# A change to a kernel

A Trainium2 kernel in Tile for eight cores. Each change is traced through the code before it is run; then its result is given, and at the end why.

## The inputs

From the reference program:

~~~python
kernel_name = 'mk_cond_seq_d2_seqx_r4_335717'
~~~

The reference program's inputs, by name, type and shape, before any split over the cores:

~~~text
x: bfloat16 [4, 512, 256]
cond_2048: bfloat16 [4, 512]
mask_BxSx1_fk1: bfloat16 [4, 512, 1]
mask_BxS_ff1: bfloat16 [4, 512]
L0_cond_ln_w: bfloat16 [256]
L0_cond_ln_b: bfloat16 [256]
L0_cond_Wq: bfloat16 [256, 256]
L0_cond_bq: bfloat16 [256]
L0_cond_Wk: bfloat16 [256, 256]
L0_cond_bk: bfloat16 [256]
L0_cond_Wv: bfloat16 [256, 256]
L0_cond_bv: bfloat16 [256]
L0_cond_W_emb: bfloat16 [512, 512]
L0_cond_b_emb: bfloat16 [512]
L0_cond_ln2_w: bfloat16 [256]
L0_cond_ln2_b: bfloat16 [256]
L0_cond_W_out: bfloat16 [256, 256]
L0_cond_b_out: bfloat16 [256]
L1_cond_norm_w: bfloat16 [256]
L1_cond_norm_b: bfloat16 [256]
L1_cond_q_w: bfloat16 [256, 256]
L1_cond_q_b: bfloat16 [256]
L1_cond_k_w: bfloat16 [256, 256]
L1_cond_k_b: bfloat16 [256]
L1_cond_v_w: bfloat16 [256, 256]
L1_cond_v_b: bfloat16 [256]
L1_cond_emb_w: bfloat16 [512, 512]
L1_cond_emb_b: bfloat16 [512]
L1_cond_sb_norm_w: bfloat16 [256]
L1_cond_sb_norm_b: bfloat16 [256]
L1_cond_out_w: bfloat16 [256, 256]
L1_cond_out_b: bfloat16 [256]
~~~

## The kernel

This version passes the check below.

~~~python
import concourse.bass as bass
from concourse import mybir
from concourse.libnrt import CoreAddress, get_dma_mask_from_physical
from concourse.replica_groups import logical_to_physical_core_id
BF = mybir.dt.bfloat16
F32 = mybir.dt.float32
ACTF = mybir.ActivationFunctionType
ALU = mybir.AluOpType
AX = mybir.AxisListType
PAIR = ("core_a", "core_b")
SHIFT = 40.0
RLO, RHI = 1e-30, 1e20
def input_shard_spec():
    return {
        "x": (PAIR, "hbm", None),
        "cond_2048": (PAIR, None),
        "mask_BxSx1_fk1": (PAIR, "hbm", None),
        "mask_BxS_ff1": (PAIR, "hbm"),
    }
def _phys(arm, rank):
    return logical_to_physical_core_id(arm.logical - arm.logical % 8 + rank, arm.node_id_4)
def _route(arm, rank):
    dst = _phys(arm, rank)
    a = CoreAddress.from_physical(dst)
    mask = get_dma_mask_from_physical(_phys(arm, arm.logical % 8), dst)
    return dict(pid=a.pnc, routing_id=a.rid, dma_engine_mask=mask)
def _to_rank0_total(arm):
    dst = _phys(arm, 0)
    return sum(bin(get_dma_mask_from_physical(_phys(arm, r), dst)).count("1") for r in range(8))
def kernel(tc, ins, outs):
    with tc.sbuf_pool(name="sb", bufs=1) as sb, tc.psum_pool(name="ps", bufs=1) as psp:
        _body(tc, ins, outs[0], sb, psp)
def _body(tc, ins, out, sb, psp):
    nc = tc.nc
    V, S, G, T = nc.vector, nc.scalar, nc.gpsimd, nc.tensor
    ET = mybir.EngineType
    count = [0]
    def sbt(shape, dt, name):
        return sb.tile(shape, dt, name=name, tag=name)
    def ps(bank, shape, dt=F32):
        count[0] += 1
        n = f"p{count[0]}"
        return psp.tile(shape, dt, name=n, tag=n, offset=bank * 2048)
    eb = sbt([128, 2, 4], F32, "eb")
    ap_ = sbt([128, 2, 128], BF, "ap")
    kp = sbt([128, 2, 2, 256], BF, "kp")
    ve = sbt([128, 4, 16, 17], BF, "ve")
    all0 = sbt([128, 8, 256], BF, "all0")
    all1 = sbt([128, 8, 256], BF, "all1")
    def col(name, n=2):
        t = sbt([128, n], BF, "c_" + name)
        nc.sync.dma_start(out=t[:], in_=ins[name].rearrange("(c p) -> p c", p=128))
        return t
    def row(name, n=256):
        t = sbt([128, n], BF, "r_" + name)
        nc.sync.dma_start(out=t[:], in_=ins[name].rearrange("(o n) -> o n", o=1).broadcast_to([128, n]))
        return t
    def wt(name, k=2, n=256):
        t = sbt([128, k, n], BF, "w_" + name)
        nc.sync.dma_start(out=t[:], in_=ins[name].rearrange("(c p) n -> p c n", p=128))
        return t
    x = sbt([128, 2, 256], BF, "x")
    nc.sync.dma_start(out=x[:], in_=ins["x"][0].rearrange("(t p) d -> p t d", p=128))
    lnw0 = col("L0_cond_ln_w")
    lnb0 = col("L0_cond_ln_b")
    cnd = sbt([128, 4], BF, "cnd")
    nc.sync.dma_start(out=cnd[:], in_=ins["cond_2048"][0].rearrange("(c p) -> p c", p=128))
    m0 = ins["mask_BxSx1_fk1"][0].rearrange("t o -> (t o)")
    mkb = sbt([128, 256], BF, "mkb")
    nc.sync.dma_start(out=mkb[:], in_=m0.rearrange("(o n) -> o n", o=1).broadcast_to([128, 256]))
    wk0 = wt("L0_cond_Wk")
    wq0 = wt("L0_cond_Wq")
    bq0 = row("L0_cond_bq")
    wv0 = wt("L0_cond_Wv")
    bv0 = row("L0_cond_bv")
    mkc0 = sbt([128, 2], BF, "mkc0")
    nc.sync.dma_start(out=mkc0[:], in_=m0.rearrange("(t p) -> p t", p=128))
    wemb0 = wt("L0_cond_W_emb", 4, 512)
    bemb0 = col("L0_cond_b_emb", 4)
    bout0 = row("L0_cond_b_out")
    ln2w0 = col("L0_cond_ln2_w")
    ln2b0 = col("L0_cond_ln2_b")
    wout0 = wt("L0_cond_W_out")
    lnw1 = col("L1_cond_norm_w")
    lnb1 = col("L1_cond_norm_b")
    wk1 = wt("L1_cond_k_w")
    wq1 = wt("L1_cond_q_w")
    qb1 = col("L1_cond_q_b")
    wv1 = wt("L1_cond_v_w")
    bv1 = row("L1_cond_v_b")
    mkc1 = sbt([128, 2], BF, "mkc1")
    nc.sync.dma_start(out=mkc1[:], in_=ins["mask_BxS_ff1"][0].rearrange("(t p) -> p t", p=128))
    wemb1 = wt("L1_cond_emb_w", 4, 512)
    bemb1 = row("L1_cond_emb_b", 512)
    ln2w1 = row("L1_cond_sb_norm_w")
    ln2b1 = row("L1_cond_sb_norm_b")
    bout1 = row("L1_cond_out_b")
    wout1 = wt("L1_cond_out_w")
    ident = sbt([128, 128], BF, "ident")
    G.memset(ident[:], 0.0)
    G.affine_select(out=ident[:], in_=ident[:], compare_op=ALU.not_equal, fill=1.0, base=0,
                    pattern=[[-1, 128]], channel_multiplier=1)
    zero = sbt([128, 512], BF, "zero")
    V.memset(zero[:], 0.0)
    ones = sbt([128, 128], BF, "ones")
    V.memset(ones[:], 1.0)
    mhalf = sbt([128, 1], F32, "mhalf")
    V.memset(mhalf[:], -0.5)
    bdm = sbt([128, 128], F32, "bdm")
    V.memset(bdm[:], 0.0)
    ind = sbt([128, 4], BF, "ind")
    V.memset(ind[:], 0.0)
    for j in range(4):
        V.memset(bdm[32 * j:32 * j + 32, 32 * j:32 * j + 32], 1.0)
        V.memset(ind[32 * j:32 * j + 32, j:j + 1], 1.0)
    par = sbt([128, 2], F32, "par")
    for i in range(2):
        V.tensor_reduce(par[:, i:i + 1], ident[:].rearrange("p (a b c) -> p a b c", a=4, b=2)[:, :, i, :],
                        AX.XY, ALU.add)
    cc_cm = tc.collective(replica_groups=[list(range(8))],
                          shared_outs=[eb[:, 1, :], ap_[:], kp[:, 1], ve[:, 2:4], all0[:], all1[:]], sems=6)
    cc = cc_cm.__enter__()
    def exchange(dst, src, sem):
        for arm in tc.SwitchCoreId([ET.Pool], n=128):
            cc.remote_dma(dst, src, remote_sem=cc.sems[sem], **_route(arm, (arm.logical % 8) ^ 1))
        cc.wait_inc(cc.sems[sem], 16, acquire=[dst])
    def warm(bank, k, n=512):
        d = ps(bank, [128, 512])
        for _ in range(k):
            T.matmul(d[:, 0:n], zero[:, 0:128], zero[:, 0:n], start=True, stop=True)
    def tof(eng, c, n, name):
        t = sbt([128, n], F32, name)
        if eng is S:
            S.copy(t[:], c)
        else:
            eng.tensor_copy(t[:], c)
        return t
    class Stats:
        def __init__(self, src, name, pr=slice(0, 128)):
            self.src, self.pr = src, pr
            self.st = sbt([128, 6], F32, name + "st")
            self.mv = sbt([128, 2], F32, name + "mv")
            self.rs = sbt([128, 1], F32, name + "rs")
        def bn(self):
            V.bn_stats(self.st[self.pr], self.src)
            return self
        def aggr(self):
            V.bn_aggr(self.mv[self.pr], self.st[self.pr])
            return self
        def rstd(self):
            V.tensor_scalar(self.mv[self.pr, 1:2], self.mv[self.pr, 1:2], 1e-5, None, ALU.add)
            G.tensor_tensor(self.rs[self.pr], self.mv[self.pr, 1:2], mhalf[self.pr], ALU.pow)
            return self
        def __getitem__(self, i):
            return (self.mv, self.rs)[i][self.pr]
    def stats(src, name):
        return Stats(src, name).bn().aggr().rstd()
    def norm(dst, src, ms):
        V.tensor_scalar(dst, src, ms[0][:, 0:1], ms[1], ALU.subtract, ALU.mult)
    with tc.manual_schedule(engines={ET.PE, ET.Activation, ET.DVE, ET.Pool}):
        warm(7, 9)
        lw0 = tof(S, lnw0[:], 2, "lw0")
        lb0 = tof(S, lnb0[:], 2, "lb0")
        cth = sbt([128, 4], F32, "cth")
        sc = sbt([128, 4], BF, "sc")
        scb = sbt([128, 4, 128], BF, "scb")
        S.activation(cth[:], cnd[:], ACTF.Tanh, scale=0.5)
        mbb = sbt([128, 256], F32, "mbb")
        S.activation(mbb[:], mkb[:], ACTF.Copy, bias=-1e6, scale=1e6)
        def ln_T(srcs, w, b, dst, nm, filler):
            h = sbt([128, 2, 256], BF, nm + "h")
            ms = [stats(srcs[t], f"{nm}{t}") for t in range(2)]
            p = [[ps(2 * t + d, [128, 128], BF) for d in range(2)] for t in range(2)]
            for t in range(2):
                norm(h[:, t, :], srcs[t], ms[t])
                for d in range(2):
                    T.transpose(p[t][d][:], h[:, t, d * 128:(d + 1) * 128], ident[:])
                filler(t)
            for t in range(2):
                tk = slice(t * 128, (t + 1) * 128)
                V.tensor_scalar(dst[:, 0, tk], p[t][0][:], w[:, 0:1], b[:, 0:1], ALU.mult, ALU.add)
                S.activation(dst[:, 1, tk], p[t][1][:], ACTF.Identity, bias=b[:, 1:2], scale=w[:, 1:2])
        x0 = sbt([128, 2, 256], BF, "x0")
        ln_T([x[:, 0, :], x[:, 1, :]], lw0, lb0, x0, "l0", lambda t: warm(7, 1))
        def proj_tok(p, w, xs, t, brow):
            T.matmul(p, ident[:], brow[:], start=True, stop=False)
            for d in range(2):
                T.matmul(p, xs[:, d, t * 128:(t + 1) * 128], w[:, d, :], start=False, stop=d == 1)
        G.tensor_scalar(cth[:], cth[:], 1.0, 0.5, ALU.add, ALU.mult)
        G.tensor_tensor(sc[:], cth[:], cnd[:], ALU.mult)
        mk0 = tof(G, mkc0[:], 2, "mk0")
        G.tensor_copy(scb[:], sc[:].unsqueeze(2).broadcast_to([128, 4, 128]))
        pkT = [ps(4 + c, [128, 256]) for c in range(2)]
        for t in range(2):
            for c in range(2):
                for d in range(2):
                    T.matmul(pkT[c][:, t * 128:(t + 1) * 128], wk0[:, d, c * 128:(c + 1) * 128],
                             x0[:, d, t * 128:(t + 1) * 128], start=d == 0, stop=d == 1)
        pq = [ps(6 + t, [128, 256]) for t in range(2)]
        pv = [ps(t, [128, 256]) for t in range(2)]
        for t in range(2):
            proj_tok(pq[t][:], wq0, x0, t, bq0)
        for t in range(2):
            proj_tok(pv[t][:], wv0, x0, t, bv0)
        kT = sbt([128, 2, 256], F32, "kT")
        kmx = sbt([128, 2], F32, "kmx")
        ekT = sbt([128, 2, 256], BF, "ekT")
        for c in range(2):
            V.tensor_tensor_reduce(kT[:, c, :], pkT[c][:], mbb[:], 1.0, -3e38, ALU.add, ALU.max, kmx[:, c:c + 1])
            V.tensor_scalar(eb[:, 0, c:c + 1], kmx[:, c:c + 1], -1.0, None, ALU.mult)
            S.activation(ekT[:, c, :], kT[:, c, :], ACTF.Exp, bias=eb[:, 0, c:c + 1], scale=1.0,
                         accum_out=eb[:, 0, 2 + c:3 + c])
        exchange(eb[:, 1, :], eb[:, 0, :], 0)
        qmx = sbt([128, 2, 8], F32, "qmx")
        qs = sbt([128, 2, 8, 32], F32, "qs")
        qe = sbt([128, 2, 256], BF, "qe")
        def qsub(t):
            pqt = pq[t][:].rearrange("p (h d) -> p h d", d=32)
            V.tensor_reduce(qmx[:, t, :], pqt, AX.X, ALU.max)
            V.tensor_tensor(qs[:, t], pqt, qmx[:, t, :].unsqueeze(2).broadcast_to([128, 8, 32]), ALU.subtract)
        pke = [ps(2 + c, [128, 2, 128], BF) for c in range(2)]
        ke = sbt([128, 2, 2, 128], BF, "ke")
        vv = sbt([128, 2, 256], BF, "vv")
        for c in range(2):
            for t in range(2):
                T.transpose(pke[c][:, t, :], ekT[:, c, t * 128:(t + 1) * 128], ident[:])
        qsub(0)
        S.activation(vv[:, 0, :], pv[0][:], ACTF.Copy, scale=mk0[:, 0:1])
        V.tensor_copy(ke[:, 0], pke[0][:])
        S.copy(ke[:, 1], pke[1][:])
        S.activation(vv[:, 1, :], pv[1][:], ACTF.Copy, scale=mk0[:, 1:2])
        qsub(1)
        pc0 = ps(5, [128, 4])
        pa = ps(4, [128, 2, 128])
        for g in range(2):
            for t in range(2):
                T.matmul(pa[:, g, :], ke[:, g, t, :], vv[:, t, g * 128:(g + 1) * 128], start=t == 0, stop=t == 1)
        for t in range(2):
            S.activation(qe[:, t, :], qs[:, t].rearrange("p h d -> p (h d)"), ACTF.Exp)
        ff = sbt([128, 2, 2], F32, "ff")
        tot = sbt([128, 2], F32, "tot")
        fs = sbt([128, 2, 2], F32, "fs")
        V.tensor_tensor(tot[:], eb[:, 0, 0:2], eb[:, 1, 0:2], ALU.min)
        V.tensor_tensor(ff[:], tot[:].unsqueeze(1).broadcast_to([128, 2, 2]), eb[:, :, 0:2], ALU.subtract)
        S.activation(ff[:], ff[:], ACTF.Exp)
        ao = sbt([128, 2, 128], BF, "ao")
        V.tensor_tensor(ao[:], pa[:], bdm[:].unsqueeze(1).broadcast_to([128, 2, 128]), ALU.mult)
        exchange(ap_[:], ao[:], 1)
        for j in range(4):
            for k in range(4):
                T.matmul(pc0[:, j:j + 1], wemb0[:, k, j * 128:(j + 1) * 128], sc[:, k:k + 1], start=k == 0, stop=k == 3)
        pqe = [ps(6 + g, [128, 256], BF) for g in range(2)]
        qeT = sbt([128, 2, 256], BF, "qeT")
        for g in range(2):
            for t in range(2):
                T.transpose(pqe[g][:, t * 128:(t + 1) * 128], qe[:, t, g * 128:(g + 1) * 128], ident[:])
        V.tensor_tensor(fs[:], ff[:], eb[:, :, 2:4], ALU.mult)
        V.tensor_tensor(tot[:], fs[:, 0, :], fs[:, 1, :], ALU.add)
        V.reciprocal(tot[:], tot[:])
        V.tensor_copy(qeT[:, 0, :], pqe[0][:])
        S.copy(qeT[:, 1, :], pqe[1][:])
        V.tensor_tensor(fs[:], ff[:], tot[:].unsqueeze(1).broadcast_to([128, 2, 2]), ALU.mult)
        pqs = ps(2, [128, 2, 2, 4])
        rq = sbt([128, 2, 2, 4], F32, "rq")
        for t in range(2):
            for g in range(2):
                T.matmul(pqs[:, t, g, :], qeT[:, g, t * 128:(t + 1) * 128], ind[:], start=True, stop=True)
        qT = sbt([128, 2, 2, 256], BF, "qT")
        for g in range(2):
            V.tensor_scalar(qT[:, 0, g, :], qeT[:, g, :], fs[:, 0, g:g + 1], None, ALU.mult)
        for g in range(2):
            V.tensor_scalar(qT[:, 1, g, :], qeT[:, g, :], fs[:, 1, g:g + 1], None, ALU.mult)
        V.reciprocal(rq[:], pqs[:])
        def cond_mm(wemb, bemb, bank):
            p = ps(bank, [128, 512])
            T.matmul(p[:], ident[:], bemb[:], start=True, stop=False)
            for k in range(4):
                T.matmul(p[:], scb[:, k, :], wemb[:, k, :], start=False, stop=k == 3)
            return p
        def cond_ab(p, w2, b2, nm):
            e = sbt([128, 512], F32, nm + "e")
            A = sbt([128, 256], F32, nm + "A")
            B = sbt([128, 256], F32, nm + "B")
            S.activation(e[:, 0:256], p[:, 0:256], ACTF.Copy, bias=1.0)
            S.copy(e[:, 256:512], p[:, 256:512])
            G.tensor_tensor(A[:], e[:, 0:256], w2[:], ALU.mult)
            G.tensor_tensor(B[:], e[:, 0:256], b2[:], ALU.mult)
            G.tensor_tensor(B[:], B[:], e[:, 256:512], ALU.add)
            return A, B
        xb = sbt([128, 2, 256], F32, "xb")
        for t in range(2):
            G.tensor_tensor(xb[:, t, :], x[:, t, :], bout0[:], ALU.add)
        e0 = sbt([128, 4], F32, "e0")
        A0 = sbt([128, 2], F32, "A0")
        B0 = sbt([128, 2], F32, "B0")
        V.tensor_tensor(e0[:], pc0[:], bemb0[:], ALU.add)
        G.tensor_scalar(A0[:], e0[:, 0:2], 1.0, None, ALU.add)
        G.tensor_tensor(B0[:], A0[:], ln2b0[:], ALU.mult)
        G.tensor_tensor(A0[:], A0[:], ln2w0[:], ALU.mult)
        G.tensor_tensor(B0[:], B0[:], e0[:, 2:4], ALU.add)
        py = [ps(t, [128, 2, 128]) for t in range(2)]
        for t in range(2):
            T.matmul(py[t][:].rearrange("p g l -> p (g l)"), zero[:, 0:128], zero[:, 0:256], start=True, stop=False,
                     skip_group_check=True)
        for t in range(2):
            for g in range(2):
                T.matmul(py[t][:, g, :], qT[:, 0, g, t * 128:(t + 1) * 128], ao[:, g, :], start=False, stop=False,
                         skip_group_check=True)
        for t in range(2):
            for g in range(2):
                T.matmul(py[t][:, g, :], qT[:, 1, g, t * 128:(t + 1) * 128], ap_[:, g, :], start=False, stop=True,
                         skip_group_check=True)
        class StyleU:
            def __init__(self, y, AB, nm, pr=slice(0, 128)):
                self.y, self.AB, self.pr = y, AB, pr
                self.ms = Stats(y, nm, pr)
                self.za = sbt([128, 256], F32, nm + "za")
                self.u = sbt([128, 256], BF, nm + "u")
            def center(self):
                V.scalar_tensor_tensor(self.za[self.pr], self.y, self.ms[0][:, 0:1], self.AB[0][self.pr],
                                       ALU.subtract, ALU.mult)
                return self
            def finish(self):
                V.scalar_tensor_tensor(self.u[self.pr], self.za[self.pr], self.ms[1], self.AB[1][self.pr],
                                       ALU.mult, ALU.add)
                return self.u
        def style_u(y, AB, nm):
            su = StyleU(y, AB, nm)
            su.ms.bn().aggr().rstd()
            return su.center()
        def style_tr(u, banks):
            pp = [ps(b, [128, 2, 128], BF) for b in banks]
            for p in pp:
                for d in range(2):
                    T.transpose(p[:, d, :], u[:, d * 128:(d + 1) * 128], ident[:])
            return pp
        def style_th(pp, nm):
            th = sbt([128, 2, 128], F32, nm + "t")
            S.activation(th[:], pp[0][:], ACTF.Tanh, scale=0.5)
            return th
        def style_out(pp, th, wout, bank, nm):
            hT = sbt([128, 2, 128], BF, nm + "hT")
            V.scalar_tensor_tensor(hT[:], th[:], 1.0, pp[1][:], ALU.add, ALU.mult)
            po = ps(bank, [128, 256])
            for d in range(2):
                T.matmul(po[:], hT[:, d, :], wout[:, d, :], start=d == 0, stop=d == 1)
            return po
        def residual(dst, po, base):
            V.scalar_tensor_tensor(dst, po[:], 0.5, base, ALU.mult, ALU.add)
        x1 = sbt([128, 2, 256], F32, "x1")
        yn = sbt([128, 2, 256], F32, "yn")
        def y_norm(t):
            V.tensor_tensor(yn[:, t, :].rearrange("p (h l) -> p h l", h=8),
                            py[t][:].rearrange("p g (h l) -> p (g h) l", h=4),
                            rq[:, t].rearrange("p g h -> p (g h)").unsqueeze(2).broadcast_to([128, 8, 32]), ALU.mult)
        zn = sbt([128, 2, 256], BF, "zn")
        h0 = sbt([128, 2, 2, 128], BF, "h0")
        po0 = [ps(4 + 3 * t, [128, 256]) for t in range(2)]
        def z_tail(t, ms):
            norm(zn[:, t, :], yn[:, t, :], ms)
            pz = [ps(b, [128, 128], BF) for b in ((2, 3), (5, 6))[t]]
            for d in range(2):
                T.transpose(pz[d][:], zn[:, t, d * 128:(d + 1) * 128], ident[:])
            for d in range(2):
                S.activation(h0[:, t, d, :], pz[d][:], ACTF.Silu, bias=B0[:, d:d + 1], scale=A0[:, d:d + 1])
            for d in range(2):
                T.matmul(po0[t][:], h0[:, t, d, :], wout0[:, d, :], start=d == 0, stop=d == 1)
        y_norm(0)
        ms0 = Stats(yn[:, 0, :], "s00").bn()
        y_norm(1)
        ms0.aggr().rstd()
        ms1 = Stats(yn[:, 1, :], "s01").bn().aggr().rstd()
        z_tail(0, ms0)
        z_tail(1, ms1)
        po0, po1 = po0
        junk = sbt([128, 1], F32, "junk")
        S.activation(junk[:], mhalf[:], ACTF.Exp)
        pc1 = cond_mm(wemb1, bemb1, 0)
        V.tensor_tensor(x1[:, 0, :], po0[:], xb[:, 0, :], ALU.add)
        lw1 = tof(G, lnw1[:], 2, "lw1")
        lb1 = tof(G, lnb1[:], 2, "lb1")
        mk1 = tof(G, mkc1[:], 2, "mk1")
        qbp = sbt([128, 2, 2], F32, "qbp")
        for c in range(2):
            for i in range(2):
                G.tensor_tensor(qbp[:, c, i:i + 1], qb1[:, c:c + 1], par[:, i:i + 1], ALU.mult)
        G.tensor_copy(ve[:, 0:2, :, 16], mkc1[:].unsqueeze(2).broadcast_to([128, 2, 16]))
        xo = sbt([128, 2, 256], BF, "xo")
        h1 = sbt([128, 2, 256], BF, "h1")
        pt = [[ps(b + d, [128, 128], BF) for d in range(2)] for b in (2, 5)]
        def l1_tr(t):
            for d in range(2):
                T.transpose(pt[t][d][:], h1[:, t, d * 128:(d + 1) * 128], ident[:])
        def l1_ev(t):
            tk = slice(t * 128, (t + 1) * 128)
            V.tensor_scalar(xo[:, 0, tk], pt[t][0][:], lw1[:, 0:1], lb1[:, 0:1], ALU.mult, ALU.add)
            S.activation(xo[:, 1, tk], pt[t][1][:], ACTF.Identity, bias=lb1[:, 1:2], scale=lw1[:, 1:2])
        m0_ = Stats(x1[:, 0, :], "l10").bn()
        V.tensor_tensor(x1[:, 1, :], po1[:], xb[:, 1, :], ALU.add)
        m0_.aggr().rstd()
        m1_ = Stats(x1[:, 1, :], "l11").bn().aggr().rstd()
        AB1 = cond_ab(pc1, ln2w1, ln2b1, "e1")
        norm(h1[:, 0, :], x1[:, 0, :], m0_)
        l1_tr(0)
        norm(h1[:, 1, :], x1[:, 1, :], m1_)
        l1_ev(0)
        l1_tr(1)
        l1_ev(1)
        def proj_T(bank, w, c):
            p = ps(bank, [128, 256])
            for d in range(2):
                T.matmul(p[:], w[:, d, c * 128:(c + 1) * 128], xo[:, d, :], start=d == 0, stop=d == 1)
            return p
        qp = sbt([128, 2, 2, 256], BF, "qp")
        def q_dve(p, c, i):
            V.tensor_scalar(qp[:, c, i, :], p[:], par[:, i:i + 1], qbp[:, c, i:i + 1], ALU.mult, ALU.add)
        def q_act(p, c, i):
            S.activation(qp[:, c, i, :], p[:], ACTF.Identity, bias=qbp[:, c, i:i + 1], scale=par[:, i:i + 1])
        pq0 = proj_T(7, wq1, 0)
        pq0b = proj_T(1, wq1, 0)
        pk0 = proj_T(4, wk1, 0)
        pk1 = proj_T(2, wk1, 1)
        q_dve(pq0, 0, 0)
        q_act(pq0b, 0, 1)
        S.copy(kp[:, 0, 0, :], pk0[:])
        S.copy(kp[:, 0, 1, :], pk1[:])
        exchange(kp[:, 1], kp[:, 0], 2)
        pq1 = proj_T(1, wq1, 1)
        fin = [sbt([128, 256], BF, f"fin{n}") for n in range(2)]
        units = ([(n, 0, 0, g) for n in range(2) for g in range(4)] + [(0, 0, 1, g) for g in range(4)] +
                 [(0, 1, c, g) for c in range(2) for g in range(4)] + [(1, 0, 1, g) for g in range(4)] +
                 [(1, 1, c, g) for c in range(2) for g in range(4)])
        groups = [units[i:i + 3] for i in range(0, 32, 3)]
        yb = [ps(n, [128, 16, 17]) for n in range(2)]
        pend = []
        def qk(i):
            us = groups[i]
            p = ps(5 - 3 * (i % 2), [128, 3, 2, 2, 128])
            P = sb.tile([128, 3, 2, 2, 128], BF, name=f"P{i}", tag="P", bufs=3)
            for mt in range(2):
                for s_, (nt, kh, c, g) in enumerate(us):
                    T.matmul(p[:, s_, mt, :, :], kp[32 * g:32 * g + 32, kh, c, mt * 128:(mt + 1) * 128],
                             qp[32 * g:32 * g + 32, c, :, nt * 128:(nt + 1) * 128], start=True, stop=True,
                             tile_position=(32 * g, 0))
            S.activation(P[:, 0:len(us)], p[:, 0:len(us)], ACTF.Exp, bias=-SHIFT)
            return P
        def av(i, P):
            for s_, (nt, kh, c, g) in enumerate(groups[i]):
                for j in range(2):
                    h = 8 * c + 2 * g + j
                    for mt in range(2):
                        T.matmul(yb[nt][:, h, :], P[:, s_, mt, j, :], ve[:, 2 * kh + mt, h, :], start=False,
                                 stop=kh == 1 and mt == 1, skip_group_check=True)
        def yzero(nt):
            T.matmul(yb[nt][:].rearrange("p h l -> p (h l)"), zero[:, 0:128], zero[:, 0:272], start=True, stop=False,
                     skip_group_check=True)
        xb1 = sbt([128, 2, 256], F32, "xb1")
        y1 = sbt([128, 2, 256], F32, "y1")
        ry = sbt([128, 2, 16], F32, "ry")
        okt = sbt([128, 36], F32, "okt")
        flag = [sbt([1, 1], mybir.dt.int32, f"flag{nt}") for nt in range(2)]
        def range_ok(nt):
            lo = 16 - 16 * nt
            cl = sbt([128, 16], F32, f"cl{nt}")
            okr = sbt([128, 1], F32, f"okr{nt}")
            okb = sbt([128, 1], BF, f"okb{nt}")
            V.tensor_scalar(cl[:], ry[:, nt, :], RLO, RHI, ALU.max, ALU.min)
            if nt == 0:
                mm = sbt([128, 4], F32, "mm")
                V.tensor_tensor(mm[:], ve[:, :, 0, 16], ve[:, :, 0, 16], ALU.mult)
                V.tensor_tensor(okt[:, 32:36], mm[:], ve[:, :, 0, 16], ALU.is_equal)
            V.tensor_tensor(okt[:, lo:lo + 16], cl[:], ry[:, nt, :], ALU.is_equal)
            V.tensor_reduce(okr[:], okt[:, lo:36], AX.X, ALU.min)
            V.tensor_copy(okb[:], okr[:])
            return okb
        def flag_mm(okb, bank):
            pf = ps(bank, [1, 1])
            T.matmul(pf[:], okb[:], ones[:, 0:1], start=True, stop=True)
            return pf
        def set_flag(nt, pf):
            V.tensor_scalar(flag[nt][:], pf[:], 127.5, None, ALU.is_lt)
        def slow_path():
            mb = sbt([128, 4], F32, "mb")
            mh = sbt([128, 2, 4], BF, "mh")
            V.tensor_scalar(mb[:], ve[:, :, 0, 16], 1.0, 1e6, ALU.subtract, ALU.mult)
            V.tensor_copy(mh[:, 0], mb[:])
            V.tensor_tensor(mh[:, 1], mb[:], mh[:, 0], ALU.subtract)
            dg = sbt([128, 2, 4, 128], BF, "dg")
            pm = ps(7, [128, 512])
            for i in range(2):
                V.tensor_tensor(dg[:, i], ident[:].unsqueeze(1).broadcast_to([128, 4, 128]),
                                mh[:, i].unsqueeze(2).broadcast_to([128, 4, 128]), ALU.mult)
                T.matmul(pm[:], ones[:], dg[:, i].rearrange("p m n -> p (m n)"), start=i == 0, stop=i == 1)
            mbs = sbt([128, 512], F32, "mbs")
            V.tensor_copy(mbs[:], pm[:])
            mx = sbt([128, 2, 16], F32, "mx")
            for h in range(16):
                c, g, j = h // 8, h // 2 % 4, h % 2
                for nt in range(2):
                    pS = ps(2 + nt, [128, 512])
                    T.matmul(pS[:], qp[32 * g:32 * g + 32, c, j, nt * 128:(nt + 1) * 128],
                             kp[32 * g:32 * g + 32, :, c, :], start=True, stop=True, tile_position=(32 * g, 0))
                    sS = sb.tile([128, 512], F32, name=f"sS{h}{nt}", tag="sS", bufs=2)
                    V.tensor_tensor_reduce(sS[:], pS[:], mbs[:], 1.0, -3e38, ALU.add, ALU.max, mx[:, nt, h:h + 1])
            V.tensor_scalar(mx[:], mx[:], -1.0, None, ALU.mult)
            mxs = sbt([128, 2, 4, 2, 16], BF, "mxs")
            for b in range(4):
                V.tensor_copy(mxs[:, :, b, 0], mx[:])
                V.tensor_tensor(mxs[:, :, b, 1], mx[:], mxs[:, :, b, 0], ALU.subtract)
            pmt = ps(4, [128, 2, 128], BF)
            for nt in range(2):
                T.transpose(pmt[:, nt, :], mxs[:, nt].rearrange("p b i h -> p (b i h)"), ident[:])
            mT = sbt([128, 256], BF, "mT")
            V.tensor_copy(mT[:], pmt[:].rearrange("p t n -> p (t n)"))
            sel = sbt([128, 16], F32, "sel")
            V.tensor_reduce(sel[:], ident[:].rearrange("p (b h) -> p h b", b=8), AX.X, ALU.add)
            mr = sbt([128, 16, 256], BF, "mr")
            V.tensor_tensor(mr[:], mT[:].unsqueeze(1).broadcast_to([128, 16, 256]),
                            sel[:].unsqueeze(2).broadcast_to([128, 16, 256]), ALU.mult)
            vp = sbt([128, 4, 16, 32], BF, "vp")
            V.memset(vp[:], 0.0)
            V.memset(vp[:, :, :, 16], 1.0)
            V.tensor_copy(vp[:, :, :, 0:16], ve[:, :, :, 0:16])
            yT = sbt([128, 4, 256], BF, "yT")
            pyt = [ps(nt, [128, 4, 4, 32], BF) for nt in range(2)]
            for p in range(8):
                c, g, k = p // 4, p % 4, p % 2
                if k == 0:
                    pY = ps(5 + p // 2 % 2, [128, 512])
                for m in range(4):
                    kh, mt = m // 2, m % 2
                    pT = ps(2 + m % 2, [128, 512])
                    T.matmul(pT[:], kp[32 * g:32 * g + 32, kh, c, mt * 128:(mt + 1) * 128],
                             qp[32 * g:32 * g + 32, c, :, :].rearrange("p j n -> p (j n)"), start=True, stop=False,
                             tile_position=(32 * g, 0))
                    T.matmul(pT[:], ones[32 * g:32 * g + 32, :],
                             mr[32 * g:32 * g + 32, 2 * p:2 * p + 2, :].rearrange("p j n -> p (j n)"),
                             start=False, stop=True, tile_position=(32 * g, 0))
                    pe = sb.tile([128, 512], BF, name=f"pe{p}{m}", tag="pe", bufs=2)
                    S.activation(pe[:], pT[:], ACTF.Exp, bias=mb[:, m:m + 1])
                    T.matmul(pY[64 * k:64 * k + 64, :], vp[:, m, 2 * p:2 * p + 2, :].rearrange("p j l -> p (j l)"), pe[:],
                             start=m == 0, stop=m == 3, tile_position=(0, 64 * k))
                for j in range(2):
                    pr = slice(64 * k + 32 * j, 64 * k + 32 * j + 32)
                    V.tensor_copy(yT[pr, p // 2, :], pY[pr, 256 * j:256 * j + 256])
                if k == 1:
                    for nt in range(2):
                        T.transpose(pyt[nt][:, p // 2].rearrange("p k l -> p (k l)"),
                                    yT[:, p // 2, nt * 128:(nt + 1) * 128], ident[:])
            for nt in range(2):
                yn_ = pyt[nt][:].rearrange("p q k l -> p (q k) l")
                rs = sbt([128, 16], F32, f"slr{nt}")
                V.reciprocal(rs[:], yn_[:, :, 16])
                V.tensor_tensor(y1[:, nt, :].rearrange("p (h l) -> p h l", h=16), yn_[:, :, 0:16],
                                rs[:].unsqueeze(2).broadcast_to([128, 16, 16]), ALU.mult)
                us = style_u(y1[:, nt, :], AB1, f"sl{nt}").finish()
                pp = style_tr(us, (7,)) * 2
                th = style_th(pp, f"sl{nt}")
                po = style_out(pp, th, wout1, 2, f"sl{nt}")
                residual(fin[nt][:], po, xb1[:, nt, :])
        def tail_norm(nt):
            V.reciprocal(ry[:, nt, :], yb[nt][:, :, 16])
            V.tensor_tensor(y1[:, nt, :].rearrange("p (h l) -> p h l", h=16), yb[nt][:, :, 0:16],
                            ry[:, nt, :].unsqueeze(2).broadcast_to([128, 16, 16]), ALU.mult)
            return style_u(y1[:, nt, :], AB1, f"s1{nt}")
        def send(nt, cond):
            dst = (all0, all1)[nt]
            for arm in tc.SwitchCoreId([ET.Pool], n=128):
                with tc.If(cond):
                    cc.rebase()
                    cc.remote_dma(dst[:, arm.logical % 8, :], fin[nt][:], remote_sem=cc.sems[4 + nt], **_route(arm, 0))
        def settle(nt):
            dst = (all0, all1)[nt]
            for arm in tc.SwitchCoreId([ET.Pool], n=128):
                if arm.logical % 8 == 0:
                    cc.wait_inc(cc.sems[4 + nt], _to_rank0_total(arm), acquire=[dst[:]])
        Ps = {0: qk(0), 1: qk(1)}
        for i in range(2):
            q_dve(pq1, 1, i)
        pvb = ps(0, [128, 2, 256])
        pv1 = [pvb[:, t, :] for t in range(2)]
        for t in range(2):
            proj_tok(pv1[t], wv1, xo, t, bv1)
        for t in range(2):
            V.tensor_scalar(ve[:, t, :, 0:16], pv1[t].rearrange("p (h l) -> p h l", h=16), mk1[:, t:t + 1], None,
                            ALU.mult)
        exchange(ve[:, 2:4], ve[:, 0:2], 3)
        last = len(groups) - 1
        done0 = max(i for i, g in enumerate(groups) if any(u[0] == 0 for u in g))
        for i in range(len(groups)):
            if i == done0 + 2:
                u0 = fu.finish()
                pz = style_tr(u0, (0,)) * 2
                th0 = style_th(pz, "s10")
            if i + 2 <= last:
                Ps[i + 2] = qk(i + 2)
            if i == 0:
                yzero(0)
                yzero(1)
            if i == done0 + 3:
                po = style_out(pz, th0, wout1, 0, "s10")
                residual(fin[0][:], po, xb1[:, 0, :])
                set_flag(0, flag_mm(okb0, 0))
                fl0 = nc.values_load(flag[0][:], engines=[ET.Pool], min_val=0, max_val=1)
                send(0, fl0 == 0)
            av(i, Ps.pop(i))
            if i == 2:
                for t in range(2):
                    G.tensor_tensor(xb1[:, t, :], x1[:, t, :], bout1[:], ALU.add)
            if i == done0:
                fu = tail_norm(0)
                okb0 = range_ok(0)
        fu = tail_norm(1)
        u1 = fu.finish()
        okb1 = range_ok(1)
        S.activation(junk[:], mhalf[:], ACTF.Silu)
        warm(2, 5)
        ppt = style_tr(u1, (3,))
        pf1 = flag_mm(okb1, 5)
        hT1 = sbt([128, 2, 128], BF, "hT1")
        S.activation(hT1[:], ppt[0][:], ACTF.Silu)
        set_flag(1, pf1)
        po = ps(4, [128, 256])
        for d in range(2):
            T.matmul(po[:], hT1[:, d, :], wout1[:, d, :], start=d == 0, stop=d == 1)
        V.tensor_tensor(fin[1][:], po[:], xb1[:, 1, :], ALU.add)
        fl1 = nc.values_load(flag[1][:], engines=[ET.Pool], min_val=0, max_val=1)
        send(1, fl1 == 0)
        fl = nc.values_load(flag[1][:], engines=[ET.PE, ET.Activation, ET.DVE, ET.Pool], min_val=0, max_val=1)
        with tc.If(fl == 1):
            slow_path()
        for nt in range(2):
            send(nt, (fl0, fl)[nt] == 1)
            settle(nt)
    cc_cm.__exit__(None, None, None)
    ov = out.rearrange("b (h t p) d -> t p (b h) d", h=2, t=2)
    pid = nc.sync.partition_id()
    with tc.If(pid == 0):
        for nt in range(2):
            nc.sync.dma_start(out=ov[nt], in_=(all0, all1)[nt][:])
~~~

## The check

Each version is built for the chip and then run in the instruction-level simulator with its race detector on. The run must end, and the outputs must be finite and agree with the reference within bounds. A version can fail by a data race, a semaphore race, a deadlock, NaN or inf, wrong values, a read of memory that it has not written, or a refusal by the build. The simulator fills memory that was never written with NaN and refuses most reads of bytes that still belong to an earlier tile. Tile gives a tile its slot at its first write; tiles of one tag take their slots in the order in which the code first writes them, while other ready work may be reordered; a deadlock over slots is found when the kernel is built.

## Change 1, to the kernel above

~~~diff
--- before.py
+++ after.py
@@ -118,7 +118,7 @@
         V.tensor_reduce(par[:, i:i + 1], ident[:].rearrange("p (a b c) -> p a b c", a=4, b=2)[:, :, i, :],
                         AX.XY, ALU.add)
     cc_cm = tc.collective(replica_groups=[list(range(8))],
-                          shared_outs=[eb[:, 1, :], ap_[:], kp[:, 1], ve[:, 2:4], all0[:], all1[:]], sems=6)
+                          shared_outs=[eb[:, 1, :], ap_[:], kp[:, 1], ve[:, 2:4], all0[:], all1[:]], sems=7)
     cc = cc_cm.__enter__()
     def exchange(dst, src, sem):
         for arm in tc.SwitchCoreId([ET.Pool], n=128):
@@ -356,13 +356,14 @@
         zn = sbt([128, 2, 256], BF, "zn")
         h0 = sbt([128, 2, 2, 128], BF, "h0")
         po0 = [ps(4 + 3 * t, [128, 256]) for t in range(2)]
-        def z_tail(t, ms):
+        pz0 = [[ps(b, [128, 128], BF) for b in bs] for bs in ((2, 3), (5, 6))]
+        def z_tr(t, ms):
             norm(zn[:, t, :], yn[:, t, :], ms)
-            pz = [ps(b, [128, 128], BF) for b in ((2, 3), (5, 6))[t]]
-            for d in range(2):
-                T.transpose(pz[d][:], zn[:, t, d * 128:(d + 1) * 128], ident[:])
-            for d in range(2):
-                S.activation(h0[:, t, d, :], pz[d][:], ACTF.Silu, bias=B0[:, d:d + 1], scale=A0[:, d:d + 1])
+            for d in range(2):
+                T.transpose(pz0[t][d][:], zn[:, t, d * 128:(d + 1) * 128], ident[:])
+        def z_out(t):
+            for d in range(2):
+                S.activation(h0[:, t, d, :], pz0[t][d][:], ACTF.Silu, bias=B0[:, d:d + 1], scale=A0[:, d:d + 1])
             for d in range(2):
                 T.matmul(po0[t][:], h0[:, t, d, :], wout0[:, d, :], start=d == 0, stop=d == 1)
         y_norm(0)
@@ -370,8 +371,10 @@
         y_norm(1)
         ms0.aggr().rstd()
         ms1 = Stats(yn[:, 1, :], "s01").bn().aggr().rstd()
-        z_tail(0, ms0)
-        z_tail(1, ms1)
+        z_tr(0, ms0)
+        z_tr(1, ms1)
+        z_out(0)
+        z_out(1)
         po0, po1 = po0
         junk = sbt([128, 1], F32, "junk")
         S.activation(junk[:], mhalf[:], ACTF.Exp)
@@ -426,59 +429,82 @@
         S.copy(kp[:, 0, 1, :], pk1[:])
         exchange(kp[:, 1], kp[:, 0], 2)
         pq1 = proj_T(1, wq1, 1)
-        fin = [sbt([128, 256], BF, f"fin{n}") for n in range(2)]
-        units = ([(n, 0, 0, g) for n in range(2) for g in range(4)] + [(0, 0, 1, g) for g in range(4)] +
-                 [(0, 1, c, g) for c in range(2) for g in range(4)] + [(1, 0, 1, g) for g in range(4)] +
-                 [(1, 1, c, g) for c in range(2) for g in range(4)])
-        groups = [units[i:i + 3] for i in range(0, 32, 3)]
-        yb = [ps(n, [128, 16, 17]) for n in range(2)]
-        pend = []
+        fin = [sbt([128, 256], BF, f"fin{n}") for n in range(4)]
+        chunks = [(0, 0, 128), (1, 0, 64), (1, 64, 64)]
+        order = [(0, 0, 0), (1, 0, 0), (0, 0, 1), (1, 0, 1), (0, 1, 0), (0, 1, 1), (1, 1, 0), (1, 1, 1),
+                 (2, 0, 0), (2, 0, 1), (2, 1, 0), (2, 1, 1)]
+        units = [(ch, kh, c, g) for ch, kh, c in order for g in range(4)]
+        groups, cap, used = [[]], 3, 0
+        for u in units:
+            w = 4 * chunks[u[0]][2]
+            if used + w > 512 * cap:
+                groups.append([])
+                cap, used = 5 - cap, 0
+            groups[-1].append((used, u))
+            used += w
+        last = len(groups) - 1
+        done = [max(i for i, gr in enumerate(groups) if any(u[0] == ch for _, u in gr)) for ch in range(3)]
+        yb = [ps(n, [128, 16, 17]) for n in (0, 1, 0)]
         def qk(i):
-            us = groups[i]
-            p = ps(5 - 3 * (i % 2), [128, 3, 2, 2, 128])
-            P = sb.tile([128, 3, 2, 2, 128], BF, name=f"P{i}", tag="P", bufs=3)
+            odd = i % 2
+            n = max(o + 4 * chunks[u[0]][2] for o, u in groups[i])
+            p = ps(5 - 2 * odd, [128, 1536 - 512 * odd])
+            P = sb.tile([128, 1536], BF, name=f"P{i}", tag="P", bufs=3)
             for mt in range(2):
-                for s_, (nt, kh, c, g) in enumerate(us):
-                    T.matmul(p[:, s_, mt, :, :], kp[32 * g:32 * g + 32, kh, c, mt * 128:(mt + 1) * 128],
-                             qp[32 * g:32 * g + 32, c, :, nt * 128:(nt + 1) * 128], start=True, stop=True,
+                for o, (ch, kh, c, g) in groups[i]:
+                    nt, t0, w = chunks[ch]
+                    T.matmul(p[:, o + 2 * w * mt:o + 2 * w * (mt + 1)],
+                             kp[32 * g:32 * g + 32, kh, c, mt * 128:(mt + 1) * 128],
+                             qp[32 * g:32 * g + 32, c, :, nt * 128 + t0:nt * 128 + t0 + w], start=True, stop=True,
                              tile_position=(32 * g, 0))
-            S.activation(P[:, 0:len(us)], p[:, 0:len(us)], ACTF.Exp, bias=-SHIFT)
+            S.activation(P[:, 0:n], p[:, 0:n], ACTF.Exp, bias=-SHIFT)
             return P
         def av(i, P):
-            for s_, (nt, kh, c, g) in enumerate(groups[i]):
+            for o, (ch, kh, c, g) in groups[i]:
+                nt, t0, w = chunks[ch]
                 for j in range(2):
                     h = 8 * c + 2 * g + j
                     for mt in range(2):
-                        T.matmul(yb[nt][:, h, :], P[:, s_, mt, j, :], ve[:, 2 * kh + mt, h, :], start=False,
-                                 stop=kh == 1 and mt == 1, skip_group_check=True)
-        def yzero(nt):
-            T.matmul(yb[nt][:].rearrange("p h l -> p (h l)"), zero[:, 0:128], zero[:, 0:272], start=True, stop=False,
+                        a = o + w * (2 * mt + j)
+                        T.matmul(yb[ch][t0:t0 + w, h, :], P[:, a:a + w], ve[:, 2 * kh + mt, h, :], start=False,
+                                 stop=kh == 1 and mt == 1, skip_group_check=True, tile_position=(0, t0))
+        def yzero(ch):
+            T.matmul(yb[ch][:].rearrange("p h l -> p (h l)"), zero[:, 0:128], zero[:, 0:272], start=True, stop=False,
                      skip_group_check=True)
         xb1 = sbt([128, 2, 256], F32, "xb1")
         y1 = sbt([128, 2, 256], F32, "y1")
         ry = sbt([128, 2, 16], F32, "ry")
         okt = sbt([128, 36], F32, "okt")
-        flag = [sbt([1, 1], mybir.dt.int32, f"flag{nt}") for nt in range(2)]
-        def range_ok(nt):
-            lo = 16 - 16 * nt
-            cl = sbt([128, 16], F32, f"cl{nt}")
-            okr = sbt([128, 1], F32, f"okr{nt}")
-            okb = sbt([128, 1], BF, f"okb{nt}")
-            V.tensor_scalar(cl[:], ry[:, nt, :], RLO, RHI, ALU.max, ALU.min)
-            if nt == 0:
-                mm = sbt([128, 4], F32, "mm")
-                V.tensor_tensor(mm[:], ve[:, :, 0, 16], ve[:, :, 0, 16], ALU.mult)
-                V.tensor_tensor(okt[:, 32:36], mm[:], ve[:, :, 0, 16], ALU.is_equal)
-            V.tensor_tensor(okt[:, lo:lo + 16], cl[:], ry[:, nt, :], ALU.is_equal)
+        cl = sbt([128, 2, 16], F32, "cl")
+        V.memset(okt[:], 1.0)
+        flag = [sbt([1, 1], mybir.dt.int32, f"flag{n}") for n in range(2)]
+        def part(ch):
+            nt, t0, w = chunks[ch]
+            return nt, slice(t0, t0 + w)
+        def range_clip(ch):
+            nt, pr = part(ch)
+            V.tensor_scalar(cl[pr, nt, :], ry[pr, nt, :], RLO, RHI, ALU.max, ALU.min)
+        def range_eq(ch):
+            nt, pr = part(ch)
+            V.tensor_tensor(okt[pr, 16 - 16 * nt:32 - 16 * nt], cl[pr, nt, :], ry[pr, nt, :], ALU.is_equal)
+        def mask_eq():
+            mm = sbt([128, 4], F32, "mm")
+            V.tensor_tensor(mm[:], ve[:, :, 0, 16], ve[:, :, 0, 16], ALU.mult)
+            V.tensor_tensor(okt[:, 32:36], mm[:], ve[:, :, 0, 16], ALU.is_equal)
+        def range_min(lo):
+            okr = sbt([128, 1], F32, f"okr{lo}")
             V.tensor_reduce(okr[:], okt[:, lo:36], AX.X, ALU.min)
+            return okr
+        def range_bf(okr, lo):
+            okb = sbt([128, 1], BF, f"okb{lo}")
             V.tensor_copy(okb[:], okr[:])
             return okb
         def flag_mm(okb, bank):
             pf = ps(bank, [1, 1])
             T.matmul(pf[:], okb[:], ones[:, 0:1], start=True, stop=True)
             return pf
-        def set_flag(nt, pf):
-            V.tensor_scalar(flag[nt][:], pf[:], 127.5, None, ALU.is_lt)
+        def set_flag(n, pf):
+            V.tensor_scalar(flag[n][:], pf[:], 127.5, None, ALU.is_lt)
         def slow_path():
             mb = sbt([128, 4], F32, "mb")
             mh = sbt([128, 2, 4], BF, "mh")
@@ -557,23 +583,51 @@
                 pp = style_tr(us, (7,)) * 2
                 th = style_th(pp, f"sl{nt}")
                 po = style_out(pp, th, wout1, 2, f"sl{nt}")
-                residual(fin[nt][:], po, xb1[:, nt, :])
-        def tail_norm(nt):
-            V.reciprocal(ry[:, nt, :], yb[nt][:, :, 16])
-            V.tensor_tensor(y1[:, nt, :].rearrange("p (h l) -> p h l", h=16), yb[nt][:, :, 0:16],
-                            ry[:, nt, :].unsqueeze(2).broadcast_to([128, 16, 16]), ALU.mult)
-            return style_u(y1[:, nt, :], AB1, f"s1{nt}")
-        def send(nt, cond):
-            dst = (all0, all1)[nt]
+                residual(fin[2 + nt][:], po, xb1[:, nt, :])
+        def y_recip(ch):
+            nt, pr = part(ch)
+            V.reciprocal(ry[pr, nt, :], yb[ch][pr, :, 16])
+        def y_scale(ch):
+            nt, pr = part(ch)
+            w = pr.stop - pr.start
+            V.tensor_tensor(y1[pr, nt, :].rearrange("p (h l) -> p h l", h=16), yb[ch][pr, :, 0:16],
+                            ry[pr, nt, :].unsqueeze(2).broadcast_to([w, 16, 16]), ALU.mult)
+            return StyleU(y1[pr, nt, :], AB1, f"s1{ch}", pr)
+        def u_tr(ch, u, bank):
+            nt, pr = part(ch)
+            w = pr.stop - pr.start
+            pz = ps(bank, [128, 2, w], BF)
+            for d in range(2):
+                T.transpose(pz[:, d, :], u[pr, d * 128:(d + 1) * 128], ident[pr, pr])
+            return pz
+        def w_out(ch, hT, bank):
+            nt, pr = part(ch)
+            po = ps(bank, [128, 256])
+            for d in range(2):
+                T.matmul(po[pr], hT[:, d, :], wout1[:, d, :], start=d == 0, stop=d == 1, tile_position=(0, pr.start))
+            return po
+        def silu_out(ch, pz, bank):
+            nt, pr = part(ch)
+            hT = sbt([128, 2, pr.stop - pr.start], BF, f"hT{ch}")
+            S.activation(hT[:], pz[:], ACTF.Silu)
+            po = w_out(ch, hT, bank)
+            return po
+        def add_x(ch, po):
+            nt, pr = part(ch)
+            V.tensor_tensor(fin[nt][pr], po[pr], xb1[pr, nt, :], ALU.add)
+        def send(chs, cond, off=0):
             for arm in tc.SwitchCoreId([ET.Pool], n=128):
                 with tc.If(cond):
                     cc.rebase()
-                    cc.remote_dma(dst[:, arm.logical % 8, :], fin[nt][:], remote_sem=cc.sems[4 + nt], **_route(arm, 0))
-        def settle(nt):
-            dst = (all0, all1)[nt]
+                    for ch in chs:
+                        nt, pr = part(ch)
+                        cc.remote_dma((all0, all1)[nt][pr, arm.logical % 8, :], fin[nt + off][pr],
+                                      remote_sem=cc.sems[4 + ch], **_route(arm, 0))
+        def settle(ch):
+            nt, pr = part(ch)
             for arm in tc.SwitchCoreId([ET.Pool], n=128):
                 if arm.logical % 8 == 0:
-                    cc.wait_inc(cc.sems[4 + nt], _to_rank0_total(arm), acquire=[dst[:]])
+                    cc.wait_inc(cc.sems[4 + ch], _to_rank0_total(arm), acquire=[(all0, all1)[nt][pr]])
         Ps = {0: qk(0), 1: qk(1)}
         for i in range(2):
             q_dve(pq1, 1, i)
@@ -585,56 +639,77 @@
             V.tensor_scalar(ve[:, t, :, 0:16], pv1[t].rearrange("p (h l) -> p h l", h=16), mk1[:, t:t + 1], None,
                             ALU.mult)
         exchange(ve[:, 2:4], ve[:, 0:2], 3)
-        last = len(groups) - 1
-        done0 = max(i for i, g in enumerate(groups) if any(u[0] == 0 for u in g))
-        for i in range(len(groups)):
-            if i == done0 + 2:
-                u0 = fu.finish()
-                pz = style_tr(u0, (0,)) * 2
-                th0 = style_th(pz, "s10")
+        dA, dB, dC = done
+        for i in range(last + 1):
+            if i == dA + 2:
+                pzA = u_tr(0, suA.finish(), 2)
+                thA = style_th([pzA], "s10")
             if i + 2 <= last:
                 Ps[i + 2] = qk(i + 2)
             if i == 0:
                 yzero(0)
                 yzero(1)
-            if i == done0 + 3:
-                po = style_out(pz, th0, wout1, 0, "s10")
-                residual(fin[0][:], po, xb1[:, 0, :])
-                set_flag(0, flag_mm(okb0, 0))
-                fl0 = nc.values_load(flag[0][:], engines=[ET.Pool], min_val=0, max_val=1)
-                send(0, fl0 == 0)
             av(i, Ps.pop(i))
             if i == 2:
                 for t in range(2):
                     G.tensor_tensor(xb1[:, t, :], x1[:, t, :], bout1[:], ALU.add)
-            if i == done0:
-                fu = tail_norm(0)
-                okb0 = range_ok(0)
-        fu = tail_norm(1)
-        u1 = fu.finish()
-        okb1 = range_ok(1)
+            if i == dA:
+                y_recip(0)
+                suA = y_scale(0)
+                suA.ms.bn().aggr().rstd()
+                suA.center()
+                range_clip(0)
+                mask_eq()
+                range_eq(0)
+                okb0 = range_bf(range_min(16), 16)
+                yzero(2)
+            if i == dB:
+                y_recip(1)
+                suB = y_scale(1)
+                suB.ms.bn().aggr().rstd()
+                suB.center()
+                range_clip(1)
+                range_eq(1)
+                set_flag(0, flag_mm(okb0, 1))
+                poA = style_out([pzA, pzA], thA, wout1, 2, "s10")
+                residual(fin[0][:], poA, xb1[:, 0, :])
+                flA = nc.values_load(flag[0][:], engines=[ET.Pool], min_val=0, max_val=1)
+                send([0], flA == 0)
+                uB = suB.finish()
+            if i == last - 1:
+                pzB = u_tr(1, uB, 1)
         S.activation(junk[:], mhalf[:], ACTF.Silu)
-        warm(2, 5)
-        ppt = style_tr(u1, (3,))
+        poB = silu_out(1, pzB, 2)
+        y_recip(2)
+        range_clip(2)
+        suC = y_scale(2)
+        range_eq(2)
+        suC.ms.bn()
+        okr = range_min(0)
+        suC.ms.aggr()
+        okb1 = range_bf(okr, 0)
+        suC.ms.rstd()
         pf1 = flag_mm(okb1, 5)
-        hT1 = sbt([128, 2, 128], BF, "hT1")
-        S.activation(hT1[:], ppt[0][:], ACTF.Silu)
+        suC.center()
         set_flag(1, pf1)
-        po = ps(4, [128, 256])
-        for d in range(2):
-            T.matmul(po[:], hT1[:, d, :], wout1[:, d, :], start=d == 0, stop=d == 1)
-        V.tensor_tensor(fin[1][:], po[:], xb1[:, 1, :], ALU.add)
+        add_x(1, poB)
+        pzC = u_tr(2, suC.finish(), 3)
+        poC = silu_out(2, pzC, 4)
+        add_x(2, poC)
         fl1 = nc.values_load(flag[1][:], engines=[ET.Pool], min_val=0, max_val=1)
-        send(1, fl1 == 0)
+        send([1, 2], fl1 == 0)
         fl = nc.values_load(flag[1][:], engines=[ET.PE, ET.Activation, ET.DVE, ET.Pool], min_val=0, max_val=1)
         with tc.If(fl == 1):
             slow_path()
-        for nt in range(2):
-            send(nt, (fl0, fl)[nt] == 1)
-            settle(nt)
+        send([0], flA == 1, 2)
+        settle(0)
+        send([1, 2], fl == 1, 2)
+        settle(1)
+        settle(2)
     cc_cm.__exit__(None, None, None)
     ov = out.rearrange("b (h t p) d -> t p (b h) d", h=2, t=2)
     pid = nc.sync.partition_id()
     with tc.If(pid == 0):
-        for nt in range(2):
-            nc.sync.dma_start(out=ov[nt], in_=(all0, all1)[nt][:])
+        nc.sync.dma_start(out=ov[0], in_=all0[:])
+        for a in (0, 64):
+            nc.sync.dma_start(out=ov[1][a:a + 64], in_=all1[a:a + 64])
~~~

### Trace

1. The hunks in order.
 - `sems=7`: one more collective semaphore, so indices 4, 5, 6 are used by `cc.sems[4 + ch]`.
 - `z_tail` is split into `z_tr`/`z_out`; `pz0` uses banks 2, 3, 5, 6 and `po0` banks 4, 7.
 - Attention: `chunks` of 128, 64, 64 queries; units of 512 or 256 columns; `p` in banks 5-7 (even `i`) or 3-4 (odd); `P` is [128,1536], tag "P", bufs 3; `yb` in banks 0, 1, 0.
 - Range checks become per-partition slices of `cl`, `ry`, `okt`; `fin` grows to four tiles.
 - New tail helpers `y_recip`, `y_scale`, `u_tr`, `w_out`, `silu_out`, `add_x`; `send` takes a chunk list and `settle` a chunk.
 - The main loop is rescheduled, and the output is stored in halves of `all1`.

2. `z_tr(0)`, `z_tr(1)`, then `z_out`. Do the banks collide? The four transposes write banks 2, 3 and 5, 6. The earlier tenants are `pqs` (bank 2, read by `V.reciprocal(rq[:], pqs[:])`), `pke[1]`, `pc0` and `pqe[0]`, all consumed earlier. The matmuls to banks 4 and 7 come after both pairs, and nothing waits in a circle. Closed.

3. Packing by hand. `w = 4 * chunks[u[0]][2]` gives 512 for chunk 0 and 256 for chunks 1 and 2; caps alternate 1536 and 1024.
 - Group 0: three chunk-0 units, g0-g2, at 0, 512, 1024.
 - Group 1: chunk 0 g3 at 0, chunk 1 g0 at 512, chunk 1 g1 at 768.
 - Group 2: chunk 1 g2 at 0 and g3 at 256, then two chunk-0 units.
 - Groups 3-7 end chunk 0, so dA = 7. Group 8: six chunk-1 units. Group 9: two chunk-1 and two chunk-2 units, dB = 9.
 - Group 10: six chunk-2 units. Groups 11 and 12: four each; last = dC = 12.
 Total is 16384 columns, and every group is filled from 0 to `n`, so `p[:, 0:n]` is wholly written before the Exp. No read of unwritten columns.

4. Does `av` find the right columns? `qk` writes `o + 2*w*mt` with `j` outer and query inner; `a = o + w * (2 * mt + j)`. For chunk 1 g1 in group 1 (o = 768, w = 64): mt 0 gives 768..895, mt 1 gives 896..1023; j=1, mt=1 reads 960..1023. Match. The 2-D output against a [32,2,w] moving operand has equal element counts, 2w; `slow_path` writes `pS[:]` from such an operand as well.

5. Which banks do the row tiles of `qk` write? `tile_position=(32 * g, 0)` puts each g on its own 32-row tile. Before the change, one unit filled [2,2,128] float32 = 2048 bytes, exactly one bank, so units of different g never shared a bank within a group. Now a 256-column unit takes 1024 bytes. Group 1, tile at bank 3: g3 is bank 3; chunk 1 g0 (512..767) and g1 (768..1023) are both bank 4. Issue order for mt=0 is g3, g0, g1: row tile 0 and then row tile 32, adjacent in the queue, both writing all 128 partitions of bank 4.

6. Is anything ordering those two? Both are on the PE queue with no tile release or reader between them. The Trainium skill's PSUM page states that different row tiles cannot access one bank at the same time, that software must order them, and that it measured an error at four or more columns per matmul; these write 128 or 256. Its TensorE page says matmuls at distinct row groups run concurrently, starts about 4 ns apart, so completing in program order does not separate their writes. Tile gives two TensorE instructions queue order only, which does not cover different row tiles in one tile. Nothing printed closes this.

7. How widespread is it? Group 2 bank 5 (g2, g3); group 4 banks 5 and 6; group 8 all three banks; groups 9-12 every bank. In group 12 bank 5 holds g0 and g1, bank 6 g2 and g3, and mt=0 issues g0, g1, g2, g3 in a row. The pattern repeats from group 1 on.

8. Accumulation in `yb`. `yzero(2)` writes bank 0 after `y_recip(0)` and `y_scale(0)` have read `yb[0]`; it precedes `av(9)`, the first chunk-2 user. Its start clears the bank and its 272 columns set the bits for all quadrants. Chunk 2 lands in `yb[2][64:128]` at column tile 64, chunk 1 in `yb[1][0:64]`, and `y_recip` reads the same slices. Closed.

9. Tail banks. `pzA` bank 2 at i=9; `poA` also bank 2, written after `hT` has read `pzA`. `pf` in bank 1 follows `y_scale(1)`, and `pzB` in bank 1 follows `set_flag(0)`. `pzC` 3 and `poC` 4 follow the Exp of group 11; `pf1` 5 follows that of group 12. DVE and PE alternate without a circle.

10. Partial partitions. `u[pr]` is written by `finish` on `pr` before `u_tr` reads it, and `ident[pr, pr]` for chunk 2 starts at 64, like the data. `fin[1]` is written on 0:64 by `add_x(1)` and 64:128 by `add_x(2)` before `send([1, 2], ...)`. `okt` is set to 1.0, then columns 16:36 are filled before `range_min(16)`, and both halves of 0:16 before `range_min(0)`.

11. Flags and semaphores. Each chunk goes once per core: fast when its flag is 0, else from `fin[nt + 2]`, which `slow_path` fills as `fin[2 + nt]`; flag 0 set implies flag 1 set, since `range_min(0)` covers columns 16:36. `cc.sems[4]`, 5 and 6 have one chunk each, and `settle` waits for the same total on each. The halves of `all1` are acquired separately. These close.

12. Weighing. Layout, data flow, tile lifetimes and semaphores hold. The fault met first is in `qk(1)`: unordered writes from row tiles 0 and 32 into bank 4, repeated in later groups. It shows as a PSUM bank conflict, if the checker models concurrent row tiles; otherwise the values would come out right. The forecast is the conflict.

Verdict before the run: it fails with a data race (chance of passing: 32 in 100).

### Result

The version failed with a data race.

~~~text
concourse.bass_interp.WorkerRaceCondition: Worker process crashed during simulation: 1 (exit code 1), 2 (exit code 1), 3 (exit code 1), 4 (exit code 1), 5 (exit code 1), 6 (exit code 1), 7 (exit code 1), 8 (exit code 1)
Worker 1 raised bass_rust.PsumBankConflict: PSUM bank conflict (core 0): PE WRITE(p43_926) and the earlier PE WRITE(p43_926) both use PSUM bank 4, partitions 0-31, and nothing orders them: the earlier instruction is PE instruction #224 and engine PE is only synchronized with PE instructions through #200. PSUM collision: two Tensor Engine matmuls from different row tiles (stationary operands at SBUF partitions 0 and 32, tiling mode 32x128) write the same PSUM bank quadrant (partitions 0-127 and 0-127) without ordering. The PE array runs different row tiles of one tiling mode concurrently; on tr [cut]
Prior Instruction I-929 :  PE Matmult out=[dt.float32@p43_926_set+512:[[1024, 128], [1, 128]]] in=[dt.bfloat16@qp_752_set+128:[[1024, 32], [256, 2], [1, 64]], dt.bfloat16@kp_102_set:[[1024, 32], [1, 128]]] start_tensor_calc=True stop_tensor_calc=True tile_size=(32, 128) tile_position=(0, 0) ldweights=False  layer=timed_kernel
Current Instruction I-930 :  PE Matmult out=[dt.float32@p43_926_set+768:[[1024, 128], [1, 128]]] in=[dt.bfloat16@qp_752_set+32896:[[1024, 32], [256, 2], [1, 64]], dt.bfloat16@kp_102_set+32768:[[1024, 32], [1, 128]]] start_tensor_calc=True stop_tensor_calc=True tile_size=(32, 128) tile_position=(32, 0) ldweights=False  layer=timed_kernel
Prior Instruction Traceback:
File "kernel.py", line 32, in kernel
_body(tc, ins, outs[0], sb, psp)
File "kernel.py", line 631, in _body
Ps = {0: qk(0), 1: qk(1)}
File "kernel.py", line 456, in qk
T.matmul(p[:, o + 2 * w * mt:o + 2 * w * (mt + 1)],
Current Instruction Trac
~~~

## Trying a fix

Steps 5 to 7 found this fault. I-929 (`p`+512, row tile 0) and I-930 (+768, row tile 32) are chunk 1's g0 and g1 in `qk(1)`, sharing bank 4. The repair must give both half-bank units one g; `qk(1)` then needs c=1 queries earlier.

~~~diff
--- before.py
+++ after.py
@@ -432,7 +432,7 @@
         fin = [sbt([128, 256], BF, f"fin{n}") for n in range(4)]
         chunks = [(0, 0, 128), (1, 0, 64), (1, 64, 64)]
-        order = [(0, 0, 0), (1, 0, 0), (0, 0, 1), (1, 0, 1), (0, 1, 0), (0, 1, 1), (1, 1, 0), (1, 1, 1),
-                 (2, 0, 0), (2, 0, 1), (2, 1, 0), (2, 1, 1)]
-        units = [(ch, kh, c, g) for ch, kh, c in order for g in range(4)]
+        order = [(0, 0, (0,)), (1, 0, (0, 1)), (0, 0, (1,)), (0, 1, (0,)), (0, 1, (1,)), (1, 1, (0, 1)),
+                 (2, 0, (0, 1)), (2, 1, (0, 1))]
+        units = [(ch, kh, c, g) for ch, kh, cs in order for g in range(4) for c in cs]
         groups, cap, used = [[]], 3, 0
         for u in units:
@@ -629,7 +629,7 @@
                 if arm.logical % 8 == 0:
                     cc.wait_inc(cc.sems[4 + ch], _to_rank0_total(arm), acquire=[(all0, all1)[nt][pr]])
-        Ps = {0: qk(0), 1: qk(1)}
         for i in range(2):
             q_dve(pq1, 1, i)
+        Ps = {0: qk(0), 1: qk(1)}
         pvb = ps(0, [128, 2, 256])
         pv1 = [pvb[:, t, :] for t in range(2)]
~~~

Every bank now holds one chunk-0 unit or a c=0, c=1 pair of one g, so no two row tiles share it. The 32 banks still pack into 13 groups with dA, dB, dC = 7, 9, 12, and kh=0 still precedes kh=1. `qk(1)` waits for `q_dve(pq1, 1, i)`, whose DVE order is unchanged. The remaining risk is a second fault in the 64-partition tail or the sends, which the first run never reached. Chance of passing: 77 in 100.

The patched version passed the check.

The run confirms the repacking and the earlier `q_dve` together; neither was tested alone, and the patched version was not run on a chip. The patch cures the fault: matmuls sharing a bank within a group now use one row tile. It keeps the change's chunks, banks and group count, but gives up the independence of `qk(1)` from c=1 queries. The `q_dve` loop could also stand between `qk(0)` and `qk(1)`. The repair did not have to give both half-bank units one `g`, as the text before the patch says: a bank for each unit would also keep the row tiles apart, with a different packing.

## Why change 1 failed

The rule is in the message and in the Trainium skill's PSUM page: different row tiles may not use one bank at the same time, and software must order them. Queue order on TensorE does not do that. Before the change each unit filled one whole bank, so units with different `g` in one group never met there. By the page's measurements a chip would be harmed too.

The trace in hindsight. The forecast was right: steps 5 and 6 decided it. The recount of step 3 holds: 16 units of 512 and 32 of 256 make 16384 columns, with dA = 7, dB = 9 and last = 12.

One small slip, step 7: "groups 9-12 every bank". Group 12 holds four 256-column units, 1024 columns, so bank 7 of its tile stays empty; only banks 5 and 6 conflict there.

The result settles the condition in step 12, "if the checker models concurrent row tiles": it does. Steps 2, 4 and 8 to 11 named no second fault; the patched version keeps the lines they treat and passed.

To carry over. When matmul outputs from different row tiles are repacked, compute the bank and the 32-partition quadrants of each piece. Check that no two row tiles of one tiling mode write one quadrant of one bank unless the later write follows an explicit drain or waits, directly or through another engine, for the earlier one to complete; queue order on TensorE is not enough.
